# Rearranged linear-term columns, half-tile prefetch of the broadcast column term, v-split gate adds and quartered final store

A Trainium2 kernel in raw Bass, reviewed for correctness before it was run.

## The reference

~~~python
import numpy as np
import jax
import jax.numpy as jnp
def _softmax(x, axis=-1):
    return jax.nn.softmax(x, axis=axis)
def _gelu(x):
    return jax.nn.gelu(x, approximate=True)
def _silu(x):
    return jax.nn.silu(x)
def _sigmoid(x):
    return jax.nn.sigmoid(x)
def _layernorm(x, axis=-1, eps=1e-5):
    m = jnp.mean(x, axis=axis, keepdims=True)
    v = jnp.var(x, axis=axis, keepdims=True)
    return (x - m) / jnp.sqrt(v + eps)
def _scatter_add(tgt, idx, src, axis=0):
    return tgt.at[idx].add(src)
def _segment_sum(src, seg, n):
    return jax.ops.segment_sum(src, seg, n)
kernel_name = 'mk_adj_seq_d1_adj_256_0780d2'
def setup_inputs(seed: int = 0):
    np.random.seed(seed)
    _w = jnp.asarray
    def _rec_inputs():
        import jax
        import jax.numpy as jnp
        _gk = jax.random.key(seed)
        x = -9.806e-05 + 1 * jax.random.normal(jax.random.fold_in(_gk, 1), (16, 1024, 256), jnp.float32)
        _a = jax.random.bernoulli(jax.random.fold_in(_gk, 2), 0.03125, (1024, 1024))
        _a = jnp.logical_or(_a, jnp.swapaxes(_a, -1, -2))
        _a = jnp.logical_or(_a, jnp.eye(1024, dtype=bool))
        _af = _a.astype(jnp.float32)
        _af = _af * jax.random.uniform(jax.random.fold_in(_gk, 3), (1024, 1024), jnp.float32, 0.05, 0.189921)
        adj = _af
        return x, adj
    x, adj = _rec_inputs()
    def _L0_gnn_setup():
        import jax, jax.numpy as jnp
        import numpy as np
        B, C, D = (16, 128, 256)
        key = jax.random.key(seed)
        ks = jax.random.split(key, 12)
        s = 0.05
        return {'h_t': jax.random.normal(ks[0], (B, C, D), jnp.float32), 'A_a': jax.random.normal(ks[1], (C, C), jnp.float32) * s, 'A_m': jax.random.normal(ks[2], (C, C), jnp.float32) * s, 'W1': jax.random.normal(ks[3], (2 * D, D), jnp.float32) * s, 'b1': jax.random.normal(ks[4], (D,), jnp.float32) * s, 'W2': jax.random.normal(ks[5], (D, 1), jnp.float32) * s, 'b2': jax.random.normal(ks[6], (1,), jnp.float32) * s, 'Wa': jax.random.normal(ks[7], (D, D), jnp.float32) * s, 'ba': jax.random.normal(ks[8], (D,), jnp.float32) * s, 'Wm': jax.random.normal(ks[9], (D, D), jnp.float32) * s, 'bm': jax.random.normal(ks[10], (D,), jnp.float32) * s, 'beta1': jnp.float32(1.0), 'beta2': jnp.float32(1.0), 'beta3': jnp.float32(1.0)}
    _L0_gnn_all = _L0_gnn_setup()
    _L0_gnn_in = {k: v for k, v in _L0_gnn_all.items() if k in ('W1', 'b1', 'W2', 'b2', 'Wa', 'ba', 'Wm', 'bm', 'beta1', 'beta2', 'beta3', )}
    del _L0_gnn_all
    return {
        "x": x,
        "adj": adj,
        "L0_gnn_W1": _L0_gnn_in["W1"],
        "L0_gnn_b1": _L0_gnn_in["b1"],
        "L0_gnn_W2": _L0_gnn_in["W2"],
        "L0_gnn_b2": _L0_gnn_in["b2"],
        "L0_gnn_Wa": _L0_gnn_in["Wa"],
        "L0_gnn_ba": _L0_gnn_in["ba"],
        "L0_gnn_Wm": _L0_gnn_in["Wm"],
        "L0_gnn_bm": _L0_gnn_in["bm"],
        "L0_gnn_beta1": _L0_gnn_in["beta1"],
        "L0_gnn_beta2": _L0_gnn_in["beta2"],
        "L0_gnn_beta3": _L0_gnn_in["beta3"],
    }
def reference(x, adj, L0_gnn_W1, L0_gnn_b1, L0_gnn_W2, L0_gnn_b2, L0_gnn_Wa, L0_gnn_ba, L0_gnn_Wm, L0_gnn_bm, L0_gnn_beta1, L0_gnn_beta2, L0_gnn_beta3):
    import jax
    import jax.numpy as jnp
    def _L0_gnn_ref(h_t, A_a, A_m, W1, b1, W2, b2, Wa, ba, Wm, bm, beta1, beta2, beta3):
        import jax, jax.numpy as jnp
        import numpy as np
        B, C, D = (16, 128, 256)
        d = h_t.shape[-1]
        pre_u = jnp.einsum('bud,dk->buk', h_t, W1[:d])
        pre_v = jnp.einsum('bvd,dk->bvk', h_t, W1[d:])
        hidden = jax.nn.relu(pre_u[:, :, None, :] + pre_v[:, None, :, :] + b1)
        S = jax.nn.sigmoid(jnp.einsum('buvk,ko->buvo', hidden, W2)[..., 0] + b2[0])
        a_t = jnp.einsum('buv,bud->bvd', S * A_a, h_t)
        m_t = jnp.einsum('uv,bud->bvd', A_m, h_t) * h_t
        z_t = beta1 * h_t + beta2 * (jnp.einsum('bvd,de->bve', a_t, Wa) + ba) + beta3 * (jnp.einsum('bvd,de->bve', m_t, Wm) + bm)
        return z_t
    x = _L0_gnn_ref(x, adj, adj, L0_gnn_W1, L0_gnn_b1, L0_gnn_W2, L0_gnn_b2, L0_gnn_Wa, L0_gnn_ba, L0_gnn_Wm, L0_gnn_bm, L0_gnn_beta1, L0_gnn_beta2, L0_gnn_beta3)
    return x
_drawn_inputs = setup_inputs
def setup_inputs(seed=0):
    import zlib
    import numpy as np
    out = dict(_drawn_inputs(seed))
    spreads = {}
    factors = {'L0_gnn_b1': 8.0}
    for name, (base, spread) in spreads.items():
        noise = np.random.default_rng([zlib.crc32(name.encode()), seed]).standard_normal(out[name].shape)
        drawn = base * np.exp(spread * noise) if base else spread * noise
        out[name] = jnp.asarray(drawn.astype(out[name].dtype))
    for name, factor in factors.items():
        out[name] = (out[name] * factor).astype(out[name].dtype)
    return out
~~~

## The kernel before

This version passed the check below.

Parts that the change does not touch are left out, as marked.

~~~python
import concourse.bass as bass
from concourse import mybir
from contextlib import ExitStack
def gnn_edges_kernel(nc, x, adj, W1, b1, W2, b2, Wa, ba, Wm, bm, beta1, beta2, beta3, out):
    fp32 = mybir.dt.float32
    fp32r = mybir.dt.float32r
    i32 = mybir.dt.int32
    ALU = mybir.AluOpType
    ACT = mybir.ActivationFunctionType
    AX = mybir.AxisListType.X
    B, N, D = x.shape
    P = 128
    NT, DT = N // P, D // P
    BANK = 512
    HT = NT // 2
    UB = VB = 64
    ST, NJ = N // UB, N // VB
    NBLK = ST * NJ
    PAIRS = NBLK // 2
    TILES = 2
    SLOTS = TILES * P
    LEFT = NT * TILES
    PASSES = P * N // SLOTS
    HALVES = 2
    GW = 16
    NG = D // GW
    CW = D + 2
    LATE = D // 2
    EG = NG // 2
    ROW = B * D
    FAR = float(2 * N * N)
    VG = 4
    NGRP = NJ // VG
    PKS = 8
    RING_D, RING_A, RING_S = 3, 2, 4
    ACT_UNITS = (3, 3)
    rows_dram = nc.dram_tensor("rows_dram", (N, 2, HALVES, ROW), fp32, kind="Internal").ap()
    whole_dram = nc.dram_tensor("whole_dram", (N * 2, ROW), fp32, kind="Internal").ap()
    hWa_dram = nc.dram_tensor("hWa_dram", (B, N, D), fp32, kind="Internal").ap()
    base_dram = nc.dram_tensor("base_dram", (B, N, D), fp32, kind="Internal").ap()
    pick_dram = nc.dram_tensor("pick_dram", (NBLK, VB, 2 * SLOTS), fp32, kind="Internal").ap()
    linear_dram = nc.dram_tensor("linear_dram", (2, N, B), fp32, kind="Internal").ap()
    sum_dram = nc.dram_tensor("sum_dram", (N * N, B), fp32, kind="Internal").ap()
    whole_rows = whole_dram.rearrange("(n w) k -> n w k", w=2)
    ctx = ExitStack()
    with ctx:
        def sb(name, shape, dt=fp32, scope=ctx):
            return scope.enter_context(nc.sbuf_tensor(name, shape, dt))
        def pb(name, shape, scope=ctx):
            return scope.enter_context(nc.psum_tensor(name, shape, fp32))
        def sem(name):
            return ctx.enter_context(nc.semaphore(name))
        def waits(eng, sem_, value):
            if not isinstance(value, int) or value > 0:
                eng.wait_ge(sem_, value)
        def finish_step(sems):
            nc.all_engine_barrier()
# ... lines 58 to 94 left out
        def left_indices(dve, link, found, out_u, out_v, out_at, base, n):
            u_, v_, far_ = left_tmp[:, 0, 0:n], left_tmp[:, 1, 0:n], left_tmp[:, 2, 0:n]
            TS, TT, STT = nc.vector.tensor_scalar, nc.vector.tensor_tensor, nc.vector.scalar_tensor_tensor
# ... lines 98 to 105 left out
        with ExitStack() as phase:
# ... lines 107 to 123 left out
            ZROWS, ZEARLY = N * N * B // (P * 1024), 2 * NT
# ... lines 125 to 133 left out
            with ExitStack() as part:
# ... lines 135 to 172 left out
                OTHERS = 8
                with nc.Block() as block:
                    @block.sync
                    def _(sp):
                        sp.dma_start(w2_all[:], W2.rearrange("k a -> a k").broadcast_to([P, D])).then_inc(w2_loaded, 16)
                        for w in range(2):
                            sp.dma_start(W1_sb[:, :, w, :], W1[w * D:(w + 1) * D, :].rearrange("(c p) k -> p c k", p=P)).then_inc(W1_loaded, 16)
# ... lines 180 to 185 left out
                    def _(act):
                        for dst, src in ((Wa_sb[:], Wa.rearrange("(c p) k -> p c k", p=P)),
# ... lines 188 to 192 left out
                                         (betas[:, 2:3], beta3.rearrange("(a k) -> a k", a=1).broadcast_to([P, 1])),
                                         (betas[:, 3:4], b2.rearrange("(a k) -> a k", a=1).broadcast_to([P, 1]))):
                            act.dma_start(dst, src).then_inc(loaded, 16)
                        act.wait_ge(W1_turned, 1)
                        nc.scalar.copy(W1_T[:].rearrange("p k d -> p (k d)"), wide[:, 0:DT * 2 * D]).then_inc(W1_ready, 1)
                        for c in range(DT):
                            act.wait_ge(hT_psum, c + 1)
                            nc.scalar.copy(hT[:, c, :], wide[:, N:2 * N]).then_inc(hT_ready, 1)
                        act.wait_ge(ordered, 2)
                        nc.scalar.copy(W1_k[:, :, 1, :], wide[:, N:2 * N].rearrange("p (c k) -> p c k", c=DT)[:, :, 0:CW]).then_inc(ordered_taken, 1)
                    @block.tensor
                    def _(pe):
                        pe.wait_ge(ident_step, 4)
                        pe.wait_ge(W1_loaded, 32)
                        for k in range(DT):
                            for w in range(2):
                                for c in range(DT):
                                    last = nc.tensor.transpose(wide[:, (k * 2 * DT + w * DT + c) * P:(k * 2 * DT + w * DT + c + 1) * P],
                                                               W1_sb[:, c, w, k * P:(k + 1) * P], ident[:])
                        last.then_inc(W1_turned, 1)
# ... lines 213 to 225 left out
                        pe.wait_ge(hT_ready, DT)
                        pe.wait_ge(order_ready, 1)
                        for w in range(2):
                            for c in range(DT):
# ... lines 230 to 284 left out
                    def _(dve):
                        done = [0]
                        def link(ins):
                            done[0] += 1
                            ins.then_inc(row_step, 1)
                            dve.wait_ge(row_step, done[0])
                        TS, TT, STT = nc.vector.tensor_scalar, nc.vector.tensor_tensor, nc.vector.scalar_tensor_tensor
                        link(nc.vector.memset(ones_row[:], 1.0))
                        link(nc.vector.memset(order[:, :, D + 1:CW], 0.0))
                        for placed_ in (place_u, place_v):
                            link(nc.vector.memset(placed_.bitcast(fp32), 0.0))
                        link(nc.vector.memset(row_weight[:].bitcast(fp32), 0.0))
                        link(nc.vector.memset(col_weight[:].bitcast(fp32), 0.0))
                        dve.wait_ge(w2_loaded, 16)
                        link(TS(positive[:], w2_all[:], 0.0, None, ALU.is_ge))
                        link(nc.vector.tensor_reduce(stat[:, 0:1], positive[:], AX, ALU.add))
                        link(TS(stat[:, 1:2], stat[:, 0:1], float(LATE), None, ALU.is_ge))
                        link(TS(major[:], positive[:], stat[:, 1:2], None, ALU.is_equal))
# ... lines 303 to 333 left out
                        link(nc.vector.tensor_copy(own_sign[:, NG - EG:NG], group_sign[:]))
                        link(nc.vector.memset(own_sign[:, NG - EG:NG - EG + 1], 0.0))
                        dve.wait_ge(order_turned, 1)
                        link(nc.vector.tensor_copy(order[:, :, 0:D], ring[:, 0:2 * BANK].rearrange("p (k c) -> p k c", k=DT)[:, :, 0:D]))
                        link(TT(signed_order[:].rearrange("p k (g w) -> p k g w", g=NG), order[:, :, 0:D].rearrange("p k (g w) -> p k g w", g=NG),
                                own_sign[:].rearrange("p (a g b) -> p a g b", a=1, b=1).broadcast_to([P, DT, NG, GW]), ALU.mult))
                        nc.vector.tensor_reduce(order[:, :, D], signed_order[:], AX, ALU.add).then_inc(order_ready, 1)
                        dve.wait_ge(b1_loaded, 16 * DT)
                        for k in range(DT):
                            TS(b1_wide[:, k, :], ones_row[:, 0:P], b1_col[:, k:k + 1], None, ALU.mult).then_inc(b1_ready, 1)
                        link(TS(mixed_sign[:], mixed_at[:], stat[:, 9:10], None, ALU.is_lt))
                        link(TS(mixed_sign[:], mixed_sign[:], 4.0, -2.0, ALU.mult, ALU.add))
                        dve.wait_ge(ident_step, 14)
# ... lines 347 to 349 left out
                                                      weight[q * UB:(q + 1) * UB, i:i + 1]).then_inc(setup, 1)
                        TS(row_weight[:, 0:1], cell_v[:, 0:1], 1.0, None, ALU.add).then_inc(setup, 1)
                        nc.vector.tensor_copy(col_weight[:, :, 1], cell_v[:]).then_inc(setup, 1)
                        dve.wait_ge(loaded, 16 * OTHERS)
                        TS(bias_row[:, 0, :], bias_row[:, 0, :], betas[:, 1:2], None, ALU.mult).then_inc(setup, 1)
                        dve.wait_ge(ordered, 1)
                        nc.vector.tensor_copy(W1_k[:, :, 0, :], wide[:, 0:N].rearrange("p (c k) -> p c k", c=DT)[:, :, 0:CW]).then_inc(ordered_taken, 1)
                        TS(Wa_sb[:], Wa_sb[:], betas[:, 1:2], None, ALU.mult).then_inc(setup, 1)
                        TS(Wm_sb[:], Wm_sb[:], betas[:, 2:3], None, ALU.mult).then_inc(setup, 1)
                        dve.wait_ge(setup, 9)
                        STT(out=bias_row[:, 0, :], in0=bias_row[:, 1, :], scalar=betas[:, 2:3], in1=bias_row[:, 0, :],
                            op0=ALU.mult, op1=ALU.add).then_inc(setup, 1)
                        dve.wait_ge(ordered, 3)
                        nc.vector.tensor_copy(b1_all[:], misc[:, 0:CW]).then_inc(ordered_taken, 1)
                        dve.wait_ge(ordered_taken, 3)
                        dve.wait_ge(setup, 10)
            RW, RPK = 3, 4
            base = sb("base", [P, NT, D], scope=phase)
            hWa = sb("hWa", [P, NT, D], scope=phase)
            whole = sb("whole", [P, RW, 2, CW], scope=phase)
            split = sb("split", [P, RW, 2, HALVES, D], fp32r, scope=phase)
            linear = sb("linear", [P, NT, 2, B], scope=phase)
            own = [sb(f"own{i}", [P, D], scope=phase) for i in range(2)]
            own_mixed = [sb(f"own_mixed{i}", [P, GW], scope=phase) for i in range(2)]
# ... lines 374 to 434 left out
            PER = 10
            FIRST = [2 + NJ * t // PER for t in range(NT)]
            USES = NT + 4
# ... lines 438 to 450 left out
            LAST_OF = sorted({PAIRS // 2 - 1, *(pairs_of(b)[-1] for b in range(B) if len(pairs_of(b)))})
# ... lines 452 to 455 left out
            with nc.Block() as block:
                @block.sync
                def _(sp):
                    def load_h(b):
                        sp.dma_start(h[b % 2][:], x[b, :, :].rearrange("(t p) d -> p t d", p=P)).then_inc(h_loaded[b % 2], 16)
                    def store_rows(b, t):
                        g = b * NT + t
                        sp.wait_ge(low_ready, g + 1)
                        sp.dma_start(rows_dram[t * P:(t + 1) * P, :, :, b * D:(b + 1) * D].rearrange("p w q k -> p (w q) k"),
                                     split[:, g % RW, :, :, :].rearrange("p w q k -> p (w q) k")
                                     .bitcast(fp32)).then_inc(rows_stored[g % RW], 16)
                        sp.dma_start(whole_rows[t * P:(t + 1) * P, :, b * D:(b + 1) * D],
                                     whole[:, g % RW, :, 0:D]).then_inc(rows_stored[g % RW], 16)
                    def row_landed(g):
                        sp.wait_ge(rows_stored[g % RW], 32 * (g // RW + 1))
                    def store_pick(p_):
                        sp.wait_ge(v_picked, unit_of[p_] + 1)
# ... lines 473 to 481 left out
                    for b in range(B):
# ... lines 483 to 504 left out
                        for i in range(2):
                            sp.wait_ge(ring_free[i], USES * b + NT + 2)
                        sp.dma_start(hWa_dram[b, :, :].rearrange("(t p) d -> p t d", p=P), hWa[:]).then_inc(hWa_stored, 16)
                        if b == B - 1:
                            sp.wait_ge(slot_free, B * NT)
                            for w in range(2):
                                sp.dma_start(linear_dram[w, :, :].rearrange("(t p) b -> p t b", p=P), linear[:, :, w, :]).then_inc(linear_stored, 16)
                            sp.wait_ge(zero_stored, 16 * ZROWS)
                            sp.wait_ge(own_ready, 1)
                            sp.dma_start(sum_dram[0:N * N:N + 1, :].rearrange("(t p) b -> p t b", p=P), own_sum[:]).then_inc(own_stored, 16)
                        for i in range(2):
                            sp.wait_ge(ring_free[i], USES * (b + 1))
                        sp.dma_start(base_dram[b, :, :].rearrange("(t p) d -> p t d", p=P), base[:]).then_inc(base_stored, 16)
                        if b + 2 < B:
# ... lines 519 to 526 left out
                def _(pe):
# ... lines 528 to 570 left out
                    for b in range(B):
# ... lines 572 to 580 left out
                                rank_left(left, v)
                        pe.wait_ge(hT_ready, DT * (b + 1))
                        for s in range(NT):
                            for w in range(2):
                                waits(pe, ring_free[w], USES * b + s)
                                for c in range(DT):
                                    last = nc.tensor.matmul(ring[:, w * BANK:w * BANK + CW], hT[:, c, s * P:(s + 1) * P], W1_k[:, c, w, :],
                                                            start=(c == 0), stop=(c == DT - 1))
                                last.then_inc(ring_full[w], 1)
                            if s == 0:
                                waits(pe, start_taken, starts_before(b))
                                waits(pe, left_taken, sum(x <= b - 1 for x in FIRST))
                                waits(pe, acc_taken, takes_before(lo))
# ... lines 594 to 626 left out
                        for i in range(HT):
                            waits(pe, ring_free[i % 2], USES * b + NT + i // 2)
                            for t in (2 * i, 2 * i + 1):
                                for c in range(DT):
# ... lines 631 to 640 left out
                        for i in range(HT):
                            waits(pe, ring_free[i % 2], USES * b + NT + 2 + i // 2)
                            for t in (2 * i, 2 * i + 1):
                                for c in range(DT):
# ... lines 645 to 651 left out
                def _(act):
                    def take_turned(b):
                        for c in range(DT):
                            act.wait_ge(hT_psum, b * DT + c + 1)
                            nc.scalar.copy(hT[:, c, :], wide[:, c * N:(c + 1) * N]).then_inc(hT_ready, 1)
                    def high(b, t):
                        g = b * NT + t
                        for i in range(2):
                            act.wait_ge(ring_free[i], USES * b + t + 1)
                        nc.scalar.copy(split[:, g % RW, :, 0, :], whole[:, g % RW, :, 0:D]).then_inc(high_ready, 1)
                    for b in range(B):
                        second = tile_at(b + 1)
                        for t in range(NT):
                            g = b * NT + t
                            act.wait_ge(ring_full[0], USES * b + t + 1)
                            waits(act, rows_stored[g % RW], 32 * (g // RW))
                            waits(act, slot_free, g - RW + 1)
                            nc.scalar.copy(whole[:, g % RW, 0, :], ring[:, 0:CW]).then_inc(ring_free[0], 1)
                            if t >= 1:
                                high(b, t - 1)
                            if t == 5 and second is not None:
                                act.wait_ge(rank_ready, second + 1)
                                if second >= 2:
                                    act.wait_ge(ranked, unit_of[(second - 1) * NJ - 1] + 1)
                                for q in range(2):
                                    nc.scalar.copy(cells[second % 2][q * UB:(q + 1) * UB, :, q * VB:(q + 1) * VB],
                                                   rank[second % 2][q * UB:(q + 1) * UB, :].rearrange("p (j v) -> p j v", v=VB)).then_inc(cells_ready, 1)
                        high(b, NT - 1)
                        waits(act, hWa_stored, b * 16)
                        for i in range(HT):
                            act.wait_ge(ring_full[i % 2], USES * b + NT + i // 2 + 1)
                            nc.scalar.copy(hWa[:, 2 * i:2 * i + 2, :].rearrange("p t k -> p (t k)"),
                                           ring[:, i % 2 * BANK:(i % 2 + 1) * BANK]).then_inc(ring_free[i % 2], 1)
                        if b + 1 < B:
                            take_turned(b + 1)
                @block.vector
                def _(dve):
# ... lines 689 to 693 left out
                    TS, TT, STT = nc.vector.tensor_scalar, nc.vector.tensor_tensor, nc.vector.scalar_tensor_tensor
# ... lines 695 to 709 left out
                    def sum_own_mixed(g):
                        dve.wait_ge(own_used, g + 1)
                        nc.vector.tensor_reduce(own_both[:, g % NT, g // NT:g // NT + 1], own_mixed[g % 2][:], AX, ALU.add).then_inc(own_summed, 1)
                    def sum_own(b):
                        dve.wait_ge(own_used, NT * (b + 1))
# ... lines 715 to 747 left out
                    def message(b, c):
                        dve.wait_ge(msg_psum, b * DT + (c + 1))
                        TT(mT[:, c, :], wide[:, c * N:(c + 1) * N], hT[:, c, :], ALU.mult).then_inc(msg_ready, 1)
                    def indices(step):
                        if step == 0:
# ... lines 753 to 773 left out
                    for b in range(B):
                        pairs = pairs_of(b)
                        left, second, first = tile_at(b), tile_at(b + 1), tile_at(b + 2)
                        for s in range(NT):
                            g = b * NT + s
                            dve.wait_ge(ring_full[1], USES * b + s + 1)
                            waits(dve, rows_stored[g % RW], 32 * (g // RW))
                            waits(dve, slot_free, g - RW + 1)
                            TT(whole[:, g % RW, 1, :], ring[:, BANK:BANK + CW], b1_all[:], ALU.add).then_inc(ring_free[1], 1)
                            if s >= 1:
                                low(b, s - 1)
# ... lines 785 to 862 left out
                        for i in range(HT):
                            dve.wait_ge(ring_full[i % 2], USES * b + NT + 2 + i // 2 + 1)
                            rows_ = base[:, 2 * i:2 * i + 2, :].rearrange("p t k -> p (t k)")
                            TT(rows_, rows_, ring[:, i % 2 * BANK:(i % 2 + 1) * BANK], ALU.add).then_inc(ring_free[i % 2], 1)
                        if left is not None:
                            dve.wait_ge(left_placed, NT * (left + 1))
# ... lines 869 to 871 left out
                def _(pool):
# ... lines 873 to 877 left out
                    for b in range(B):
# ... lines 879 to 889 left out
                        for t in range(NT):
                            g = b * NT + t
                            for i in range(2):
                                pool.wait_ge(ring_free[i], USES * b + t + 1)
                            waits(pool, own_used, g - 1)
                            nc.gpsimd.tensor_tensor(own[g % 2][:], whole[:, g % RW, 0, 0:D], whole[:, g % RW, 1, 0:D], ALU.add).then_inc(own_part, 1)
                            pool.wait_ge(own_part, g + 1)
                            nc.gpsimd.tensor_copy(linear[:, t, :, b:b + 1], whole[:, g % RW, :, D:D + 1]).then_inc(slot_free, 1)
            nc.all_engine_barrier()
        v_loaded = [sem(f"v_loaded{i}") for i in range(VG)]
        u_loaded = [sem(f"u_loaded{i}") for i in range(2)]
        filled_d = sem("filled_d")
        filled_a = sem("filled_a")
        drained_d = sem("drained_d")
# ... lines 904 to 915 left out
        UNITS_D = [[("e", 0), ("e", 1), ("l", 3)], [("e", 0), ("e", 1), ("l", 3)]]
        ND = sum(len(u) for u in UNITS_D)
        NA = sum(ACT_UNITS)
        LB = BANK // LATE
        TURN = ST // VG
        blocks = [(k % ST, (k - TURN * jj) // ST % NGRP * VG + jj) for k in range(ST * NGRP) for jj in range(VG)]
        n_blk = len(blocks)
        SPAN = n_blk // (LEFT + 1)
        QUARTER = ROW // 4
        LD, LA = 5, 6
# ... lines 926 to 933 left out
        RAW = 2
        AHEAD = n_blk - 8
        assert all(n < AHEAD - 8 for n, (s_, j_) in enumerate(blocks) if s_ < 4 and j_ < 2)
        raw = [shared[:, 2 * ROW + i * P * B:2 * ROW + (i + 1) * P * B].rearrange("p (v b) -> p v b", b=B) for i in range(RAW)]
        hWa_ahead = [shared[:, i * ROW:(i + 1) * ROW].rearrange("p (b d) -> p b d", d=D) for i in range(RAW)]
        sum_uv = sum_dram.rearrange("(u v) b -> u v b", v=N)
        raw_loaded = [sem(f"raw_loaded{i}") for i in range(RAW)]
        raw_again = sem("raw_again")
        hWa_loaded = [sem(f"hWa_loaded{i}") for i in range(NT)]
        u_ready = sem("u_ready")
        of_u_loaded = sem("of_u_loaded")
        of_v_loaded = sem("of_v_loaded")
        def load_of_v(sp, vt):
            sp.dma_start(of_v[:].rearrange("p v b -> p (v b)"), linear_dram[1, vt * P:(vt + 1) * P, :]
                         .rearrange("(a v) b -> a (v b)", a=1).broadcast_to([P, P * B])).then_inc(of_v_loaded, 16)
        with ExitStack() as phase:
            u_t = [first_u, sb("u_t1", [P, ROW], fp32r, scope=phase)]
            v_t = [first_v, *[sb(f"v_t{i}", [P, ROW], fp32r, scope=phase) for i in range(1, VG)]]
            pk = [places, *[sb(f"pk{i}", [P, 2 * SLOTS], fp32r, scope=phase) for i in range(1, PKS)]]
            left_rows = [shared[:, i * ROW:(i + 1) * ROW] for i in range(TILES)]
            left_cols = shared[:, 2 * ROW:3 * ROW]
            junk = sb("junk", [P, RING_A, BANK], scope=phase)
            group_sum = [sb(f"group_sum{i}", [P, TILES, B, EG], scope=phase) for i in range(2)]
            mixed = [sb(f"mixed{i}", [P, TILES, B, GW], scope=phase) for i in range(2)]
# ... lines 958 to 970 left out
            with nc.Block() as block:
                @block.sync
                def _(sp):
# ... lines 974 to 991 left out
                    for n in range(n_blk):
# ... lines 993 to 996 left out
                        if n >= VG:
                            k, jj = (n - 1) // VG + 1, (n - 1) % VG
                            if k % ST == TURN * jj and k < ST * NGRP:
                                load_v(k, jj)
                        if n % VG == 0 and n // VG + 1 < n_blk // VG:
                            load_u(n // VG + 1)
                        if n == n_blk - 2 * VG:
                            sp.dma_start(of_u[:], linear_dram[0, :, :].rearrange("(t p) b -> p t b", p=P)).then_inc(of_u_loaded, 16)
                            load_of_v(sp, 0)
                        if n == AHEAD:
                            sp.wait_ge(left_added, LEFT)
                            sp.wait_ge(left_d, LD * LEFT)
                            sp.wait_ge(left_a, LA * LEFT)
                            sp.wait_ge(left_scattered, 16 * (LEFT - 2))
                            for i in range(RING_S):
                                sp.wait_ge(scattered[i], 16 * TILES * ((AHEAD - 8 - i + RING_S - 1) // RING_S))
                            for t in range(RAW):
                                sp.dma_start(raw[t], sum_uv[t * P:(t + 1) * P, 0:P, :]).then_inc(raw_loaded[t], 16)
                                sp.dma_start(hWa_ahead[t], hWa_dram[:, t * P:(t + 1) * P, :].rearrange("b p d -> p b d")).then_inc(hWa_loaded[t], 16)
                    for i in range(RING_S):
# ... lines 1017 to 1019 left out
                def _(pe):
                    def both(dst, part, b, n, t):
                        k, at = n // VG, t * P
                        dst = dst.rearrange("p (b k) -> p b k", k=LATE)
# ... lines 1024 to 1056 left out
                def _(dve):
# ... lines 1058 to 1067 left out
                    for n in range(n_blk):
                        par = n % 2
                        waits(dve, totalled, n - 1)
                        for t in range(TILES):
# ... lines 1072 to 1083 left out
                            dve.wait_ge(drained_d, d - 1)
                            nc.vector.tensor_reduce(group_sum[par][:, t, :, 0], mixed[par][:, t, :, :], AX, ALU.add).then_inc(mixed_done, 1)
                        w, step = left_step(n)
                        if 0 <= w < LEFT and step < LD:
# ... lines 1088 to 1092 left out
                            if step < 4:
                                some = slice(step * LB, (step + 1) * LB)
                                pure(left_sum[:, lt, some, :], early(rows_, step * LB, LB))
                                sign_mixed(left_mixed[:, some, :], early(rows_, step * LB, LB), LB).then_inc(left_d, 1)
                            else:
                                dve.wait_ge(left_d, w * LD + 4)
                                lates(left_late[:, lt, 3 * LB:4 * LB], late(rows_, 3 * LB, LB))
                                nc.vector.tensor_reduce(left_sum[:, lt, :, 0], left_mixed[:], AX, ALU.add).then_inc(left_d, 1)
                    dve.wait_ge(of_u_loaded, 16)
                    nc.vector.tensor_scalar(of_u[:], of_u[:], half_sign[:, 0:1], betas[:, 3:4], ALU.mult, ALU.add).then_inc(u_ready, 1)
# ... lines 1103 to 1130 left out
                def _(pool):
                    TT = nc.gpsimd.tensor_tensor
# ... lines 1133 to 1206 left out
        with nc.If(passes > 1):
            with nc.Fori(1, passes):
# ... lines 1209 to 1215 left out
                for t in range(NT):
                    with ExitStack() as phase:
# ... lines 1218 to 1233 left out
                        SETS, PICKED = 4, 4 + 14
                        with nc.Block() as block:
# ... lines 1236 to 1278 left out
                            def _(dve):
# ... lines 1280 to 1284 left out
                                TS, TT, STT = nc.vector.tensor_scalar, nc.vector.tensor_tensor, nc.vector.scalar_tensor_tensor
# ... lines 1286 to 1331 left out
            with nc.Block() as block:
                @block.sync
                def _(sp):
                    for t in range(RAW):
                        sp.dma_start(raw[t], sum_uv[t * P:(t + 1) * P, 0:P, :]).then_inc(raw_again, 16)
                    sp.wait_ge(raw_again, 16 * RAW)
            nc.all_engine_barrier()
        work.close()
        with ExitStack() as phase:
            GM, ADJ, MASKS = 4, 5, 2
            hWa_all = [*hWa_ahead, *[sb(f"hWa_all{t}", [P, B, D], scope=phase) for t in range(RAW, NT)]]
            warm = sb("warm", [P, 1], scope=phase)
            adj_b = [sb(f"adj_b{i}", [P, P], scope=phase) for i in range(ADJ)]
            masked = [sb(f"masked{i}", [P, B, P], scope=phase) for i in range(GM)]
            z = sb("z", [P, B, D], scope=phase)
            z_psum = [pb(f"z_psum{i}", [P, BANK], scope=phase) for i in range(B // 2)]
            adj_loaded = [sem(f"adj_loaded{i}") for i in range(ADJ)]
            raw_added = sem("raw_added")
            gate_made = sem("gate_made")
            z_loaded = sem("z_loaded")
# ... lines 1352 to 1356 left out
            HB = B // MASKS
            def step_done(eng, k):
                vt, t = divmod(k, NT)
                if k < 0:
                    return
                if t == NT - 1:
                    eng.wait_ge(z_summed, (B // 2) * (vt + 1))
                else:
                    eng.wait_ge(gate_used, (NT - 1) * vt + t + 1)
            with nc.Block() as block:
                @block.sync
                def _(sp):
                    for vt in range(NT):
                        for t in range(NT):
                            k = vt * NT + t
                            if k >= RAW:
                                sp.wait_ge(raw_added, k - RAW + 2)
                                sp.dma_start(raw[k % RAW], sum_uv[t * P:(t + 1) * P, vt * P:(vt + 1) * P, :]).then_inc(raw_loaded[k % RAW], 16)
                            waits(sp, gate_masked, MASKS * (k - ADJ + 1))
                            sp.dma_start(adj_b[k % ADJ][:], adj[t * P:(t + 1) * P, vt * P:(vt + 1) * P]).then_inc(adj_loaded[k % ADJ], 16)
                            if RAW <= k < NT:
                                sp.dma_start(hWa_all[t][:], hWa_dram[:, t * P:(t + 1) * P, :].rearrange("b p d -> p b d")).then_inc(hWa_loaded[t], 16)
                @block.gpsimd
                def _(pool):
                    for vt in range(NT):
                        pool.wait_ge(of_v_loaded, 16 * (vt + 1))
                        for t in range(NT):
                            k = vt * NT + t
                            pool.wait_ge(raw_loaded[k % RAW], 16 * (k // RAW + 1))
                            step_done(pool, k - GM)
                            for m in range(MASKS if k == 0 else 1):
                                some = slice(m * HB, (m + 1) * HB) if k == 0 else slice(0, B)
                                nc.gpsimd.tensor_tensor(masked[k % GM][:, some, :].rearrange("p b v -> p v b"), raw[k % RAW][:, :, some],
                                                        of_v[:, :, some], ALU.add).then_inc(raw_added, 1)
                @block.vector
                def _(dve):
                    def finish(vt):
                        dve.wait_ge(z_loaded, 16 * (vt + 1))
                        for q in range(B // 2):
                            dve.wait_ge(z_summed, (B // 2) * vt + q + 1)
                            rows_ = z[:, 2 * q:2 * q + 2, :].rearrange("p b d -> p (b d)")
                            nc.vector.tensor_tensor(rows_, rows_, z_psum[q][:], ALU.add).then_inc(z_ready, 1)
                    for vt in range(NT):
                        for t in range(NT):
# ... lines 1401 to 1404 left out
                            for m in range(MASKS):
                                rows_ = masked[k % GM][:, m * HB:(m + 1) * HB, :]
                                dve.wait_ge(gate_made, MASKS * k + m + 1)
                                nc.vector.tensor_tensor(rows_, rows_,
                                                        adj_b[k % ADJ][:].rearrange("p (a v) -> p a v", a=1).broadcast_to([P, HB, P]),
# ... lines 1410 to 1412 left out
                def _(pe):
                    for vt in range(NT):
                        for t in range(NT):
# ... lines 1416 to 1418 left out
                            for b in range(B):
                                if b % HB == 0:
                                    pe.wait_ge(gate_masked, MASKS * k + b // HB + 1)
                                if t == 0 and b % 2 == 0:
                                    waits(pe, z_ready, (vt - 1) * (B // 2) + b // 2 + 1)
                                last = nc.tensor.matmul(z_psum[b // 2][:, (b % 2) * D:(b % 2 + 1) * D], masked[k % GM][:, b, :],
                                                        hWa_all[t][:, b, :], start=(t == 0 and b % 2 == 0), stop=(t == NT - 1),
# ... lines 1426 to 1431 left out
                def _(act):
                    def store(vt):
                        act.wait_ge(z_ready, (B // 2) * (vt + 1))
                        act.dma_start(out[:, vt * P:(vt + 1) * P, :].rearrange("b p d -> p b d"), z[:]).then_inc(z_stored, 16)
                    def load_base(vt):
                        waits(act, z_stored, 16 * vt)
                        act.dma_start(z[:], base_dram[:, vt * P:(vt + 1) * P, :].rearrange("b p d -> p b d")).then_inc(z_loaded, 16)
                    act.wait_ge(u_ready, 1)
                    nc.scalar.activation(warm[:], half_sign[:, 0:1], ACT.Sigmoid)
                    for vt in range(NT):
                        for t in range(NT):
                            k = vt * NT + t
                            act.wait_ge(raw_added, k + 2 if k else 1)
                            if t == NT - 1 and vt + 1 < NT:
                                load_of_v(act, vt + 1)
                            for b in range(B):
                                if k == 0 and b == HB:
                                    act.wait_ge(raw_added, 2)
                                last = nc.scalar.activation(masked[k % GM][:, b, :], masked[k % GM][:, b, :], ACT.Sigmoid,
                                                            bias=of_u[:, t, b:b + 1], scale=half_sign[:, 0:1])
                                if (b + 1) % HB == 0:
                                    last.then_inc(gate_made, 1)
                            if t == 2 and vt:
                                store(vt - 1)
                            if t == 5:
                                load_base(vt)
                    store(NT - 1)
                    act.wait_ge(z_stored, 16 * NT)
_INS = ['x', 'adj', 'L0_gnn_W1', 'L0_gnn_b1', 'L0_gnn_W2', 'L0_gnn_b2', 'L0_gnn_Wa', 'L0_gnn_ba', 'L0_gnn_Wm',
        'L0_gnn_bm', 'L0_gnn_beta1', 'L0_gnn_beta2', 'L0_gnn_beta3']
_OUTS = [((16, 1024, 256), 'float32')]
def kernel(**inputs):
    import numpy as _np
    import concourse.bacc as _bacc
# ... lines 1466 to 1469 left out
    for name in _INS:
# ... lines 1471 to 1473 left out
        args.append(nc.dram_tensor(f"in_{name}_dram", a.shape, _mybir.dt.from_np(a.dtype), kind="ExternalInput").ap())
    for i, (shape, dtype) in enumerate(_OUTS):
        dt = _mybir.dt.from_np(_np.dtype(dtype))
        args.append(nc.dram_tensor(f"out_{i}_dram", shape, dt, kind="ExternalOutput").ap())
# ... lines 1478 to 1482 left out
~~~

## The change

The linear terms of both node roles move into the two spare columns of the second weight block. The first projection matmul and its ACT evacuation then shrink to D columns, and Pool takes both linear terms from one row. In the last phase the broadcast `of_v` term is loaded in halves of 64 columns through three rotating half buffers on the sync queue. Pool adds each gate tile in two halves, so a new column tile need not wait for a whole broadcast. The last output tile is stored in four pieces as its pairs finish.

~~~diff
--- before.py
+++ after.py
@@ -198,9 +198,11 @@
                         for c in range(DT):
                             act.wait_ge(hT_psum, c + 1)
                             nc.scalar.copy(hT[:, c, :], wide[:, N:2 * N]).then_inc(hT_ready, 1)
                         act.wait_ge(ordered, 2)
-                        nc.scalar.copy(W1_k[:, :, 1, :], wide[:, N:2 * N].rearrange("p (c k) -> p c k", c=DT)[:, :, 0:CW]).then_inc(ordered_taken, 1)
+                        of_w = wide[:, N:2 * N].rearrange("p (c k) -> p c k", c=DT)
+                        nc.scalar.copy(W1_k[:, :, 1, 0:D], of_w[:, :, 0:D]).then_inc(ordered_taken, 1)
+                        nc.scalar.copy(W1_k[:, :, 1, D + 1:CW], of_w[:, :, D + 1:CW]).then_inc(ordered_taken, 1)
                     @block.tensor
                     def _(pe):
                         pe.wait_ge(ident_step, 4)
                         pe.wait_ge(W1_loaded, 32)
@@ -289,9 +291,9 @@
                             ins.then_inc(row_step, 1)
                             dve.wait_ge(row_step, done[0])
                         TS, TT, STT = nc.vector.tensor_scalar, nc.vector.tensor_tensor, nc.vector.scalar_tensor_tensor
                         link(nc.vector.memset(ones_row[:], 1.0))
-                        link(nc.vector.memset(order[:, :, D + 1:CW], 0.0))
+                        link(nc.vector.memset(order[:, :, D:D + 1], 0.0))
                         for placed_ in (place_u, place_v):
                             link(nc.vector.memset(placed_.bitcast(fp32), 0.0))
                         link(nc.vector.memset(row_weight[:].bitcast(fp32), 0.0))
                         link(nc.vector.memset(col_weight[:].bitcast(fp32), 0.0))
@@ -336,9 +338,9 @@
                         dve.wait_ge(order_turned, 1)
                         link(nc.vector.tensor_copy(order[:, :, 0:D], ring[:, 0:2 * BANK].rearrange("p (k c) -> p k c", k=DT)[:, :, 0:D]))
                         link(TT(signed_order[:].rearrange("p k (g w) -> p k g w", g=NG), order[:, :, 0:D].rearrange("p k (g w) -> p k g w", g=NG),
                                 own_sign[:].rearrange("p (a g b) -> p a g b", a=1, b=1).broadcast_to([P, DT, NG, GW]), ALU.mult))
-                        nc.vector.tensor_reduce(order[:, :, D], signed_order[:], AX, ALU.add).then_inc(order_ready, 1)
+                        nc.vector.tensor_reduce(order[:, :, D + 1], signed_order[:], AX, ALU.add).then_inc(order_ready, 1)
                         dve.wait_ge(b1_loaded, 16 * DT)
                         for k in range(DT):
                             TS(b1_wide[:, k, :], ones_row[:, 0:P], b1_col[:, k:k + 1], None, ALU.mult).then_inc(b1_ready, 1)
                         link(TS(mixed_sign[:], mixed_at[:], stat[:, 9:10], None, ALU.is_lt))
@@ -352,17 +354,19 @@
                         nc.vector.tensor_copy(col_weight[:, :, 1], cell_v[:]).then_inc(setup, 1)
                         dve.wait_ge(loaded, 16 * OTHERS)
                         TS(bias_row[:, 0, :], bias_row[:, 0, :], betas[:, 1:2], None, ALU.mult).then_inc(setup, 1)
                         dve.wait_ge(ordered, 1)
-                        nc.vector.tensor_copy(W1_k[:, :, 0, :], wide[:, 0:N].rearrange("p (c k) -> p c k", c=DT)[:, :, 0:CW]).then_inc(ordered_taken, 1)
+                        of_w = wide[:, 0:N].rearrange("p (c k) -> p c k", c=DT)
+                        nc.vector.tensor_copy(W1_k[:, :, 0, 0:D], of_w[:, :, 0:D]).then_inc(ordered_taken, 1)
+                        nc.vector.tensor_copy(W1_k[:, :, 1, D:D + 1], of_w[:, :, D + 1:CW]).then_inc(ordered_taken, 1)
                         TS(Wa_sb[:], Wa_sb[:], betas[:, 1:2], None, ALU.mult).then_inc(setup, 1)
                         TS(Wm_sb[:], Wm_sb[:], betas[:, 2:3], None, ALU.mult).then_inc(setup, 1)
                         dve.wait_ge(setup, 9)
                         STT(out=bias_row[:, 0, :], in0=bias_row[:, 1, :], scalar=betas[:, 2:3], in1=bias_row[:, 0, :],
                             op0=ALU.mult, op1=ALU.add).then_inc(setup, 1)
                         dve.wait_ge(ordered, 3)
                         nc.vector.tensor_copy(b1_all[:], misc[:, 0:CW]).then_inc(ordered_taken, 1)
-                        dve.wait_ge(ordered_taken, 3)
+                        dve.wait_ge(ordered_taken, 5)
                         dve.wait_ge(setup, 10)
             RW, RPK = 3, 4
             base = sb("base", [P, NT, D], scope=phase)
             hWa = sb("hWa", [P, NT, D], scope=phase)
@@ -583,9 +587,10 @@
                         for s in range(NT):
                             for w in range(2):
                                 waits(pe, ring_free[w], USES * b + s)
                                 for c in range(DT):
-                                    last = nc.tensor.matmul(ring[:, w * BANK:w * BANK + CW], hT[:, c, s * P:(s + 1) * P], W1_k[:, c, w, :],
+                                    cols = (D, CW)[w]
+                                    last = nc.tensor.matmul(ring[:, w * BANK:w * BANK + cols], hT[:, c, s * P:(s + 1) * P], W1_k[:, c, w, 0:cols],
                                                             start=(c == 0), stop=(c == DT - 1))
                                 last.then_inc(ring_full[w], 1)
                             if s == 0:
                                 waits(pe, start_taken, starts_before(b))
@@ -665,9 +670,9 @@
                             g = b * NT + t
                             act.wait_ge(ring_full[0], USES * b + t + 1)
                             waits(act, rows_stored[g % RW], 32 * (g // RW))
                             waits(act, slot_free, g - RW + 1)
-                            nc.scalar.copy(whole[:, g % RW, 0, :], ring[:, 0:CW]).then_inc(ring_free[0], 1)
+                            nc.scalar.copy(whole[:, g % RW, 0, 0:D], ring[:, 0:D]).then_inc(ring_free[0], 1)
                             if t >= 1:
                                 high(b, t - 1)
                             if t == 5 and second is not None:
                                 act.wait_ge(rank_ready, second + 1)
@@ -893,9 +898,9 @@
                                 pool.wait_ge(ring_free[i], USES * b + t + 1)
                             waits(pool, own_used, g - 1)
                             nc.gpsimd.tensor_tensor(own[g % 2][:], whole[:, g % RW, 0, 0:D], whole[:, g % RW, 1, 0:D], ALU.add).then_inc(own_part, 1)
                             pool.wait_ge(own_part, g + 1)
-                            nc.gpsimd.tensor_copy(linear[:, t, :, b:b + 1], whole[:, g % RW, :, D:D + 1]).then_inc(slot_free, 1)
+                            nc.gpsimd.tensor_copy(linear[:, t, :, b:b + 1], whole[:, g % RW, 1, D:CW].rearrange("p (w a) -> p w a", a=1)).then_inc(slot_free, 1)
             nc.all_engine_barrier()
         v_loaded = [sem(f"v_loaded{i}") for i in range(VG)]
         u_loaded = [sem(f"u_loaded{i}") for i in range(2)]
         filled_d = sem("filled_d")
@@ -941,12 +946,13 @@
         raw_again = sem("raw_again")
         hWa_loaded = [sem(f"hWa_loaded{i}") for i in range(NT)]
         u_ready = sem("u_ready")
         of_u_loaded = sem("of_u_loaded")
-        of_v_loaded = sem("of_v_loaded")
-        def load_of_v(sp, vt):
-            sp.dma_start(of_v[:].rearrange("p v b -> p (v b)"), linear_dram[1, vt * P:(vt + 1) * P, :]
-                         .rearrange("(a v) b -> a (v b)", a=1).broadcast_to([P, P * B])).then_inc(of_v_loaded, 16)
+        of_v_loaded = [sem(f"of_v_loaded{i}") for i in range(2)]
+        HV = P // 2
+        def load_of_v(eng, i, dst):
+            eng.dma_start(dst.rearrange("p v b -> p (v b)"), linear_dram[1, i * HV:(i + 1) * HV, :]
+                          .rearrange("(a v) b -> a (v b)", a=1).broadcast_to([P, HV * B])).then_inc(of_v_loaded[i % 2], 16)
         with ExitStack() as phase:
             u_t = [first_u, sb("u_t1", [P, ROW], fp32r, scope=phase)]
             v_t = [first_v, *[sb(f"v_t{i}", [P, ROW], fp32r, scope=phase) for i in range(1, VG)]]
             pk = [places, *[sb(f"pk{i}", [P, 2 * SLOTS], fp32r, scope=phase) for i in range(1, PKS)]]
@@ -1001,9 +1007,10 @@
                         if n % VG == 0 and n // VG + 1 < n_blk // VG:
                             load_u(n // VG + 1)
                         if n == n_blk - 2 * VG:
                             sp.dma_start(of_u[:], linear_dram[0, :, :].rearrange("(t p) b -> p t b", p=P)).then_inc(of_u_loaded, 16)
-                            load_of_v(sp, 0)
+                            for i in range(2):
+                                load_of_v(sp, i, of_v[:, i * HV:(i + 1) * HV, :])
                         if n == AHEAD:
                             sp.wait_ge(left_added, LEFT)
                             sp.wait_ge(left_d, LD * LEFT)
                             sp.wait_ge(left_a, LA * LEFT)
@@ -1339,8 +1346,9 @@
         work.close()
         with ExitStack() as phase:
             GM, ADJ, MASKS = 4, 5, 2
             hWa_all = [*hWa_ahead, *[sb(f"hWa_all{t}", [P, B, D], scope=phase) for t in range(RAW, NT)]]
+            of_vs = [of_v[:, 0:HV, :], of_v[:, HV:P, :], sb("of_v_next", [P, HV, B], scope=phase)[:]]
             warm = sb("warm", [P, 1], scope=phase)
             adj_b = [sb(f"adj_b{i}", [P, P], scope=phase) for i in range(ADJ)]
             masked = [sb(f"masked{i}", [P, B, P], scope=phase) for i in range(GM)]
             z = sb("z", [P, B, D], scope=phase)
@@ -1368,27 +1376,32 @@
                 def _(sp):
                     for vt in range(NT):
                         for t in range(NT):
                             k = vt * NT + t
+                            if t == 1 and vt + 1 < NT:
+                                load_of_v(sp, 2 * vt + 2, of_vs[(2 * vt + 2) % 3])
+                            if t == 1 and vt:
+                                sp.wait_ge(raw_added, 2 * (k - RAW) + 1)
+                                load_of_v(sp, 2 * vt + 1, of_vs[(2 * vt + 1) % 3])
                             if k >= RAW:
-                                sp.wait_ge(raw_added, k - RAW + 2)
+                                sp.wait_ge(raw_added, 2 * (k - RAW + 1))
                                 sp.dma_start(raw[k % RAW], sum_uv[t * P:(t + 1) * P, vt * P:(vt + 1) * P, :]).then_inc(raw_loaded[k % RAW], 16)
                             waits(sp, gate_masked, MASKS * (k - ADJ + 1))
                             sp.dma_start(adj_b[k % ADJ][:], adj[t * P:(t + 1) * P, vt * P:(vt + 1) * P]).then_inc(adj_loaded[k % ADJ], 16)
                             if RAW <= k < NT:
                                 sp.dma_start(hWa_all[t][:], hWa_dram[:, t * P:(t + 1) * P, :].rearrange("b p d -> p b d")).then_inc(hWa_loaded[t], 16)
                 @block.gpsimd
                 def _(pool):
                     for vt in range(NT):
-                        pool.wait_ge(of_v_loaded, 16 * (vt + 1))
                         for t in range(NT):
                             k = vt * NT + t
                             pool.wait_ge(raw_loaded[k % RAW], 16 * (k // RAW + 1))
                             step_done(pool, k - GM)
-                            for m in range(MASKS if k == 0 else 1):
-                                some = slice(m * HB, (m + 1) * HB) if k == 0 else slice(0, B)
-                                nc.gpsimd.tensor_tensor(masked[k % GM][:, some, :].rearrange("p b v -> p v b"), raw[k % RAW][:, :, some],
-                                                        of_v[:, :, some], ALU.add).then_inc(raw_added, 1)
+                            for m in range(2):
+                                pool.wait_ge(of_v_loaded[m], 16 * (vt + 1))
+                                some = slice(m * HV, (m + 1) * HV)
+                                nc.gpsimd.tensor_tensor(masked[k % GM][:, :, some].rearrange("p b v -> p v b"), raw[k % RAW][:, some, :],
+                                                        of_vs[(2 * vt + m) % 3], ALU.add).then_inc(raw_added, 1)
                 @block.vector
                 def _(dve):
                     def finish(vt):
                         dve.wait_ge(z_loaded, 16 * (vt + 1))
@@ -1440,24 +1453,23 @@
                     nc.scalar.activation(warm[:], half_sign[:, 0:1], ACT.Sigmoid)
                     for vt in range(NT):
                         for t in range(NT):
                             k = vt * NT + t
-                            act.wait_ge(raw_added, k + 2 if k else 1)
-                            if t == NT - 1 and vt + 1 < NT:
-                                load_of_v(act, vt + 1)
+                            act.wait_ge(raw_added, 2 * (k + 1))
                             for b in range(B):
-                                if k == 0 and b == HB:
-                                    act.wait_ge(raw_added, 2)
                                 last = nc.scalar.activation(masked[k % GM][:, b, :], masked[k % GM][:, b, :], ACT.Sigmoid,
                                                             bias=of_u[:, t, b:b + 1], scale=half_sign[:, 0:1])
                                 if (b + 1) % HB == 0:
                                     last.then_inc(gate_made, 1)
                             if t == 2 and vt:
                                 store(vt - 1)
                             if t == 5:
                                 load_base(vt)
-                    store(NT - 1)
-                    act.wait_ge(z_stored, 16 * NT)
+                    for q in range(4):
+                        act.wait_ge(z_ready, (B // 2) * (NT - 1) + 2 * (q + 1))
+                        act.dma_start(out[4 * q:4 * q + 4, (NT - 1) * P:NT * P, :].rearrange("b p d -> p b d"),
+                                      z[:, 4 * q:4 * q + 4, :]).then_inc(z_stored, 16)
+                    act.wait_ge(z_stored, 16 * (NT + 3))
 _INS = ['x', 'adj', 'L0_gnn_W1', 'L0_gnn_b1', 'L0_gnn_W2', 'L0_gnn_b2', 'L0_gnn_Wa', 'L0_gnn_ba', 'L0_gnn_Wm',
         'L0_gnn_bm', 'L0_gnn_beta1', 'L0_gnn_beta2', 'L0_gnn_beta3']
 _OUTS = [((16, 1024, 256), 'float32')]
 def kernel(**inputs):
~~~

## The check

The check is the build for the chip, then a run in the instruction-level simulator with its race detector on. The run must end, and the outputs must be finite and agree with the reference within bounds. The ways it can end:

A. it passes
B. a data race: two accesses to the same memory (SBUF, PSUM or DRAM) that nothing orders, a PSUM bank conflict among them
C. a semaphore race: a wait that different increments can meet, or an increment or clear that is not ordered with a wait and can change what the wait sees
D. deadlock or hang: instructions wait on each other for ever, whether the build finds the cycle, the simulator stops, or the run times out
E. NaN or inf turns up in an output or on the way
F. wrong values: finite, but they differ from the reference by more than the check allows
G. a read of memory that was never written or still holds another tile's data, or an access out of bounds
H. the build refuses the kernel: no space, an operand or instruction that the hardware rules do not allow, or a check of the builder such as low-precision accumulation
I. the chip stops the program with an error

## The review, before the run

**Linear columns: safe.**
- `order` column D is now zero and column D+1 holds the signed sum. `W1_k[:, :, 1, D]` takes the u sum from the w=0 result, and `D + 1` takes the v sum from the w=1 result.
- `b1_all` carries its sum only at D+1, so the bias still joins the v term once. Pool's `whole[:, g % RW, 1, D:CW]` gives [P, 2, 1] in the order u, v, which matches `linear`.
- The unwritten `W1_k[:, :, 0, D:CW]` and `whole[..., 0, D:CW]` have no reader in the shown code. The matmul uses `cols = (D, CW)[w]`, and both widths are even.
- `ordered_taken` gets 2 from ACT and 3 from DVE, and the wait is 5. ACT reads the upper two banks of `wide` and DVE the lower two.

**Gate pipeline: safe.**
- `raw_added` now counts two per step. ACT waits `2 * (k + 1)`, and the `raw` reload waits `2 * (k - RAW + 1)`, so both halves of step k-2 are done.
- The v-split shapes agree at [P, 64, 16].

**Final store: safe.** Each quarter waits for two more pairs of `z_ready`. The total of 7 + 4 stores is `16 * (NT + 3)`.

**SBUF: tight.** The visible last-phase tiles come to about 207 KiB: `shared` 48 (taken as three ROWs), six `hWa_all` 96, `masked` 32, `z` 16, `of_v` 8, the new half 4, and small ones. About 208 KiB is usable, so it appears to fit.

**Half buffers: the least trusted place.** Half i lives in `of_vs[i % 3]`. At sync step k = 8vt+1 there are two loads.

The second load, half 2vt+1, replaces half 2vt-2. That half's last reader is Pool step 8vt-1, m=0, which is add number 16vt-1. The wait `2 * (k - RAW) + 1` equals 16vt-1, so this load is ordered.

The first load, half 2vt+2, replaces half 2vt-1. Its last reader is Pool step 8vt-1, m=1, add number 16vt. `load_of_v(sp, 2 * vt + 2, ...)` is issued before any wait of this step. The newest `raw_added` wait is from step 8vt, for 2*(8vt-1) = 16vt-2.

With vt=1:
- Sync has seen 14 adds when it issues half 4 into `of_vs[1]`, which is `of_v[:, HV:P, :]`.
- Add 16 (k=7, m=1) still has to read half 1 there.
- The only other wait, `gate_masked` at k=8, asks for 8, which covers steps up to 3. It says nothing about step 7.
- Nothing orders the DMA write after Pool's read.

The overlap is also real in time. Sync reaches this load just after Pool finishes step 6, while both half adds of step 7 remain. The wait that would cover it, `2 * (k - RAW + 1)` = 16, stands a few lines below the load.

**Semaphore by parity: also weak.** Half 2 is issued at k=1 with no wait, and nothing has yet waited for half 0 on `of_v_loaded[0]`. Half 4 is likewise issued before Pool has waited for half 2. The Trainium skill's page "DMA: Bandwidth & Descriptors" says two DMAs in flight on one semaphore can fill each other's count. A strict detector could report this first. `of_v_loaded[1]` is sound, because each of its loads follows Pool's wait for the previous one.

**Deadlock: none found.** Half 2vt+1 needs only add 16vt-1, which does not depend on that half.

Chances: A 4%, B 57%, C 28%, D 1%, E 1%, F 3%, G 1%, H 4%, I 1%.

Forecast: B

## The result

The version failed with a data race.

~~~text
RaceCondition: Single-core race (core 0)
READ(of_v) without proper synchronization with prior op WRITE(of_v) that updates of_v_loaded0 to 48, but this READ only waited on of_v_loaded0 >= 32. The prior op is SDMA packets on HWDGE queue of SP (qSPDynamicHW) engines 0,1,2,3,4,5,6,7,8,9,10,11,12,13,14,15 (#1305 on engine 0).
Prior Instruction I-45783 :  SP DMACopy out=[dt.float32@of_v_set+1024:[[2048, 128], [1, 1024]]] in=[dt.float32@linear_dram_set+20480:[[0, 128], [1, 1024]]] queue=qSPDynamicHW mode=Copy oob_is_err=True cce_op=AluOpType.bypass single_packet=False ant_dge_precooked=True  update:S[of_v_loaded0]+=16
Current Instruction I-46068 :  PL TensorTensor wait:S[of_v_loaded1]>=16 out=[dt.float32@masked3_set+64:[[2048, 128], [1, 64], [128, 16]]] in=[dt.float32@shared_set+11264:[[12288, 128], [1, 1024]], dt.float32@of_v_set+1024:[[2048, 128], [1, 1024]]] op=AluOpType.add  update:S[raw_added]++1
~~~

## The repair

A later version passed the same check. Against the failing version:

~~~diff
--- before.py
+++ after.py
@@ -1371,25 +1371,26 @@
                     eng.wait_ge(z_summed, (B // 2) * (vt + 1))
                 else:
                     eng.wait_ge(gate_used, (NT - 1) * vt + t + 1)
             with nc.Block() as block:
                 @block.sync
                 def _(sp):
                     for vt in range(NT):
                         for t in range(NT):
                             k = vt * NT + t
-                            if t == 1 and vt + 1 < NT:
-                                load_of_v(sp, 2 * vt + 2, of_vs[(2 * vt + 2) % 3])
                             if t == 1 and vt:
                                 sp.wait_ge(raw_added, 2 * (k - RAW) + 1)
                                 load_of_v(sp, 2 * vt + 1, of_vs[(2 * vt + 1) % 3])
                             if k >= RAW:
                                 sp.wait_ge(raw_added, 2 * (k - RAW + 1))
+                            if t == 3 and vt + 1 < NT:
+                                load_of_v(sp, 2 * vt + 2, of_vs[(2 * vt + 2) % 3])
+                            if k >= RAW:
                                 sp.dma_start(raw[k % RAW], sum_uv[t * P:(t + 1) * P, vt * P:(vt + 1) * P, :]).then_inc(raw_loaded[k % RAW], 16)
                             waits(sp, gate_masked, MASKS * (k - ADJ + 1))
                             sp.dma_start(adj_b[k % ADJ][:], adj[t * P:(t + 1) * P, vt * P:(vt + 1) * P]).then_inc(adj_loaded[k % ADJ], 16)
                             if RAW <= k < NT:
                                 sp.dma_start(hWa_all[t][:], hWa_dram[:, t * P:(t + 1) * P, :].rearrange("b p d -> p b d")).then_inc(hWa_loaded[t], 16)
                 @block.gpsimd
                 def _(pool):
                     for vt in range(NT):
                         for t in range(NT):
~~~

## Which parts matter

Each of these was run through the same check:

- only the part of the repair at lines 1380 to 1381 (from `if t == 1 and vt + 1 < NT:`) of the failing version: deadlocked ("DeadlockException: Deadlock detected! / simulate(): machine quiescent with 21 timeline(s) still parked — deadlock: /   core 0 I-45789: parked on SemWait { wait: SyncWait { sync_type: semaphore, id: 231, ant_name: Some("raw_added"), wait_mode: sem_ge_imm, wait_value: Some(18), wait_reg: None }, receive_overhead_ns: 0 }")
- only the part of the repair at lines 1387 to 1387 (from `sp.dma_start(raw[k % RAW], sum_uv[t * P:(t + 1) * P, vt * P:(vt + 1) *`) of the failing version: failed with a data race ("RaceCondition: Single-core race (core 0) / WRITE(of_v_next) without proper synchronization with prior op WRITE(of_v_next) that updates of_v_loaded0 to 32, but this WRITE only waited on of_v_loaded0 >= 16. Both are SDMA packets (numbered per (queue, engine) ring, over the whole run, in the order their producers registered them): prior is packets on HWDGE queue of SP (qSPDynamicHW) engines 0,1,2,3,4,5,6,7,8,9,10,11,12,13,14,15 (#1283 on engine 0); current is packets on HWDGE queue of SP (qSPDynamicHW) engines 0,1,2,3,4,5,6,7,8,9,10,11,12,13,14,15 (#1288 on")

## Why

**The fault.** In the sync block of the last phase, this load is issued before any wait of its own step:

`if t == 1 and vt + 1 < NT:`
`load_of_v(sp, 2 * vt + 2, of_vs[(2 * vt + 2) % 3])`

Half i lives in `of_vs[i % 3]`, so half 2vt+2 overwrites half 2vt-1. Pool reads that half last at step k = 8vt-1 with m = 1. With two adds per step, this is add number 16vt.

**Decoding the message.**
- The DMA source offset 20480 is 16384 + 4·1024, so this is half 4, issued at vt = 1, t = 1, k = 9.
- Its destination `of_v_set+1024` is `of_v[:, HV:P, :]`, which is `of_vs[1]`.
- Halves 0, 2 and 4 share `of_v_loaded[0]`, so half 4 takes it to 48.
- The reader waits for `of_v_loaded1` >= 16, which is vt = 0, m = 1. It therefore expects half 1 in the same bytes.
- `masked3` leaves k = 3 or k = 7.

**Why k = 7.** Before k = 9, sync's newest `raw_added` wait is at k = 8: 2·(8-2+1) = 14. Adds 1 to 14 are steps 0 to 6, so step 3 is ordered before the load. Step 7's second half is add 16 and is not. The `gate_masked` wait at k = 8 asks for 8, which covers only steps 0 to 3. The tool met the write first and then the read, and nothing ordered the two.

For vt = 0 the same line fills the fresh `of_v_next` and overwrites nothing.

**The repair.** It moves the load to t == 3, below `sp.wait_ge(raw_added, 2 * (k - RAW + 1))`. At k = 8vt+3 that wait is 16vt+4, which is past add 16vt. The overwrite is now truly ordered after the last read, so this is a cure and not a silenced check.

The new place also has a second effect. Pool waits for half 2vt on `of_v_loaded[0]` before add 16vt+1, and sync now sees a later count. Each even-half load therefore starts only after the previous one on that semaphore has been waited for.

The second `if k >= RAW:` only restores the guard on the `raw` load. The odd-half load is unchanged. Its wait 2·(k-RAW)+1 = 16vt-1 already covers the last read of the half it replaces.

**The parts.** The repair is one move, and neither side of it passes alone.
- With only the deletion, no half 2 is loaded and `of_v_loaded[0]` stays at 16. Pool at k = 8, m = 0 waits for 32 before it can make add 17. Sync goes on to k = 10 and waits for `raw_added` 2·(10-2+1) = 18, the printed value, while the count stands at 16. Sync waits for Pool, and Pool waits for a load that no line issues.
- With only the insertion, half 2 is loaded at k = 1 and again at k = 3. The run reports two unordered writes of `of_v_next`.

**Not settled.** The message says the read had waited for `of_v_loaded0 >= 32`, although Pool's own waits in vt = 0 ask for 16. Where the tool takes 32 from is not shown. Whether the load would pass at t == 1 just below the wait for 16 is not run. That place orders the read, but it does not cover Pool's wait for half 2vt. No output was compared, so the size of the error is unknown.

## On a chip

Yes, it could do harm: if half 4 lands before Pool's second add of step 7, the gates of row tile 7 for columns 64 to 127 of the first column tile take v terms belonging to the third tile, and nothing in the kernel would notice. This rests on the code and on the Trainium skill's page "DMA: Bandwidth & Descriptors", which says DMA engines do not wait on semaphores, so the semaphore wait that orders the write has to stand on the issuing sequencer. How often the timing would hit on a chip is not run.

## The review in hindsight

The review was right, in both letter and place. The deciding step was numbering Pool's adds and comparing the last read with sync's newest wait: "Sync has seen 14 adds when it issues half 4 into `of_vs[1]`", against "Add 16 (k=7, m=1) still has to read half 1 there." The message shows the same buffer, the same half and the same reader. Checking `gate_masked` closed the only other path that could have ordered the two.

The 28% on C came from the parity semaphore: "A strict detector could report this first." The detector did not report it first. The repaired position also orders those loads after Pool's waits on `of_v_loaded[0]`.

The review also said "The overlap is also real in time." No durations were worked out there, but the order of the two instructions in the message, the write before the read, agrees with it.

## What to carry to other kernels

When a buffer set is rotated, number the reader's operations. For each refill, compare the last read of the slot being replaced with the newest wait on each semaphore that stands above the refill in the issuing engine's code. A wait of sufficient value a few lines below the load, as the failing version had at k = 9, does not order that load. When several loads share one completion semaphore and a wait counts only the earlier ones, also check that those have been waited for before a later one is issued. The skill's DMA page says that with two transfers in flight on one semaphore, the later one's early completions can fill the count awaited for the earlier one.
